# A change to a kernel

A Trainium2 kernel in raw Bass. Each change is traced through the code before it is run; then its result is given, and at the end why.

## The inputs

From the reference program:

~~~python
kernel_name = 'mk_pixart_resid_d2_seqx_r4_68aa6a'
~~~

The reference program's inputs, by name, type and shape:

~~~text
x: float32 [16, 256, 256]
cond_1024: float32 [16, 256]
ctx_1024: float32 [16, 256, 256]
L0_xcond_W: float32 [256, 256]
L0_xcond_U: float32 [256, 256]
L0_ffn_Win: float32 [256, 64]
L0_ffn_bin_: float32 [64]
L0_ffn_W1: float32 [64, 16]
L0_ffn_b1: float32 [64, 16]
L0_ffn_W2: float32 [64, 16]
L0_ffn_b2: float32 [64]
L0_ffn_Wout: float32 [64, 256]
L0_ffn_bout: float32 [256]
L1_xcond_attn1_wq: float32 [256, 1024]
L1_xcond_attn1_wk: float32 [256, 1024]
L1_xcond_attn1_wv: float32 [256, 1024]
L1_xcond_attn1_wo: float32 [1024, 256]
L1_xcond_attn1_bo: float32 [256]
L1_xcond_attn2_wq: float32 [256, 1024]
L1_xcond_attn2_wk: float32 [256, 1024]
L1_xcond_attn2_wv: float32 [256, 1024]
L1_xcond_attn2_wo: float32 [1024, 256]
L1_xcond_attn2_bo: float32 [256]
L1_xcond_ff_w1: float32 [256, 2048]
L1_xcond_ff_b1: float32 [2048]
L1_xcond_ff_w2: float32 [1024, 256]
L1_xcond_ff_b2: float32 [256]
L1_xcond_norm1_w: float32 [256, 512]
L1_xcond_norm1_b: float32 [512]
L1_xcond_norm2_w: float32 [256, 512]
L1_xcond_norm2_b: float32 [512]
L1_xcond_norm3_w: float32 [256, 512]
L1_xcond_norm3_b: float32 [512]
L1_ffn_router_w: float32 [8, 256]
L1_ffn_wg: float32 [8, 256, 1024]
L1_ffn_wu: float32 [8, 256, 1024]
L1_ffn_wd: float32 [8, 1024, 256]
~~~

## The kernel

This version passes the check below. Parts that the changes do not touch are left out, as marked.

~~~python
from contextlib import ExitStack, contextmanager
import concourse.bass as bass
from concourse import mybir
ALU = mybir.AluOpType
ACT = mybir.ActivationFunctionType
AX = mybir.AxisListType
F32 = mybir.dt.float32
F32R = mybir.dt.float32r
U32 = mybir.dt.uint32
BF16 = mybir.dt.bfloat16
P = 128
class Tally:
# ... lines 13 to 22 left out
    before = [(t, t.base, t.n) for t in tallies]
# ... lines 24 to 32 left out
def build(nc, x_in, cond_in, ctx_in, L0W, L0U, Win, bin_, W1, b1, W2, b2, Wout, bout,
          wq1, wk1, wv1, wo1, bo1, wq2, wk2, wv2, wo2, bo2, ffw1, ffb1, ffw2, ffb2,
          n1w, n1b, n2w, n2b, n3w, n3b, router_w, wg, wu, wd, out):
    B, S, D = x_in.shape
    DK = D // P
# ... lines 38 to 45 left out
    DI = wq1.shape[1]
    DH = 64
    HP = DI // P
# ... lines 49 to 62 left out
    CUTS = 2 * HP + NF
# ... lines 64 to 66 left out
    with ExitStack() as ctx:
# ... lines 68 to 71 left out
        bank = [ctx.enter_context(nc.psum_tensor(f"bank{i}", [P, 512], F32)) for i in range(8)]
# ... lines 73 to 207 left out
        def raw_sources(i):
            if i < 2 * HP:
                a, cols = i // HP, slice(i % HP * P, (i % HP + 1) * P)
                return wq_t[a][:, :, cols], wk_t[a][:, :, cols]
            f = i - 2 * HP
# ... lines 213 to 223 left out
        IN_FRONT = [0, 1, 2, 3] + list(range(2 * HP, CUTS))
# ... lines 225 to 565 left out
        ctx_cut = sem("ctx_cut")
# ... lines 567 to 597 left out
        v_done = sem("v_done")
        v_ready = sem("v_ready")
# ... lines 600 to 608 left out
        o_ready = sem("o_ready")
# ... lines 610 to 634 left out
        SL = 4 * HP
        UNITS = GB * NF
        PER = SL + UNITS
        FRESH = [4, 5, 6, 7] + list(range(2 * HP, 3 * HP))
# ... lines 639 to 642 left out
        def fresh_raw(n):
            half = 1 - n % 2
            return flat_tiles(xgs[1] if n < HP else hat)[:, half * 2 * DK * P:(half + 1) * 2 * DK * P]
# ... lines 646 to 661 left out
        def pair_of(N):
            return N // 2
# ... lines 664 to 784 left out
        with nc.Block() as block:
            @block.sync
            def _(sp):
                def load_tile(n):
# ... lines 789 to 799 left out
                    if n in FRESH:
# ... lines 801 to 803 left out
                        elif n == 2 * HP:
                            sp.wait_ge(z_started, 1)
                        elif n == 2 * HP + 1:
# ... lines 807 to 811 left out
                def tile_of(r):
                    return (r // (2 * HP)) * HP + r % HP if r < SL else 2 * HP + (r - SL) % NF
# ... lines 814 to 855 left out
            def _(pool):
# ... lines 857 to 869 left out
                def ctx_lo(g):
                    for k in range(DK):
                        pool.wait_ge(ctx_hi, DK * g + k + 1)
                        pool.tensor_tensor(ctx_p[1][:, k, :], ctxT[:, k, :], as_f32(ctx_p[0][:, k, :]),
                                           ALU.subtract).then_inc(ctx_cut, 1)
# ... lines 875 to 902 left out
                def slots(g):
# ... lines 904 to 912 left out
                    if g == 0:
                        for n in FRESH[1:HP // 2]:
# ... lines 915 to 933 left out
                front_pool(pool)
                pool.wait_ge(setup_small, 16 * SMALL)
                x1_powers(0)
                ctx_lo(0)
                x2_power()
                pool.wait_ge(raw_lo, len(pieces))
                for g in range(G):
                    slots(g)
                power(every)
                routing_iotas(pool)
            @block.scalar
            def _(act):
                def hi_ctx(g):
                    for k in range(DK):
                        act.wait_ge(ctx_saved, DK * g + k + 1)
                        act.activation(ctx_p[0][:, k, :], ctxT[:, k, :], ACT.Copy).then_inc(ctx_hi, 1)
                def turned_x1(g, l):
                    act.wait_ge(x1_turned, 2 * g + l + 1)
                    act.activation(nTB[:, :, l * S:(l + 1) * S], bank[7][:, :].rearrange("p (k n) -> p k n", k=DK),
                                   ACT.Copy).then_inc(x1T_saved, 1)
                def turned_x3(g, k, b):
                    act.wait_ge(x3_turned, DK * g + k + 1)
                    act.activation(nT3[:, k, :], bank[b][:, :], ACT.Copy).then_inc(x3T_saved, 1)
                def save_low(g):
                    act.wait_ge(low_done, g + 1)
                    act.activation(lowT, bank[7][:, 0:S], ACT.Identity, bias=bin2[:, 0:1]).then_inc(low_ready, 1)
                def relus_of(g, js):
                    act.wait_ge(low_ready, g + 1)
                    for j in js:
                        if j >= 4:
                            act.wait_ge(relu_used, INNER * g + j - 3)
                        act.activation(relus[j % 4], lowT, ACT.Relu, scale=small_w[:, 0, j:j + 1],
                                       bias=b1_sb[:, j:j + 1]).then_inc(relu_ready, 1)
                def gelu_of(g, u):
                    if g == 0 and u == 0:
                        act.wait_ge(dve_own, GT * G + 1)
                    n, f = UNITS * g + u + 1, u % NF
                    act.wait_ge(unit_done, n)
                    act.activation(gelu[u % 2], bank[up_bank(u)][:, S:2 * S], ACT.Gelu,
                                   bias=ffb1_sb[:, f + NF:f + NF + 1]).then_inc(gelu_ready, 1)
                def gated_hi_of(g, u):
                    act.wait_ge(gated_sum, UNITS * g + u + 1)
                    act.activation(gated_p[u % RINGS][0], bank[up_bank(u)][:, 0:S], ACT.Copy).then_inc(gated_hi, 1)
                def unit(g, u):
                    gelu_of(g, u)
                    gated_hi_of(g, u)
                def lane_hi(n, l, b):
                    act.wait_ge(modulated, n)
                    act.activation(h_p[0][:, :, l * S:(l + 1) * S], bank[b][:, :].rearrange("p (k n) -> p k n", k=DK),
                                   ACT.Copy).then_inc(h_hi_ready, 1)
                def save_qk(g, s):
                    N, b = SL * g + s, qk_bank(s)
                    act.wait_ge(qk_done, N + 1)
                    act.activation(qk_p[N % 2][0][:, 0:S], b[:, 0:S], ACT.Copy, scale=SCALE)
                    act.activation(qk_p[N % 2][0][:, S:2 * S], b[:, S:2 * S], ACT.Copy).then_inc(qk_hi, 1)
                def exps(g, s, u):
                    N = SL * g + s
                    act.wait_ge(negmax_ready, 2 * N + u + 1)
                    for t in range(BT):
                        last = act.activation(probs[u][:, t, :], bank[u][:, t * S:(t + 1) * S], ACT.Exp,
                                              bias=nmx[:, u, t:t + 1], accum_out=rsum[:, u, t:t + 1])
                    last.then_inc(exp_ready, 1)
                def save_pT(g, s, u):
                    act.wait_ge(pT_done, 2 * (SL * g + s) + u + 1)
                    act.activation(pT[s % 2][u][:, :, :], bank[2 + u][:, :].rearrange("p (k q) -> p k q", k=BT),
                                   ACT.Copy).then_inc(pT_saved, 1)
                def save_v(g, s):
                    act.wait_ge(v_done, (SL - 1) * g + s + 2)
                    act.activation(v_at[(s // 2 + 1) % 2][:, s % 2, :], bank[5][:, 0:2 * P], ACT.Copy).then_inc(v_ready, 1)
                def o_hi(g, s):
                    act.wait_ge(o_done, pair_of(SL * g + s) + 1)
                    act.activation(o_p[0], bank[5][:, :], ACT.Copy).then_inc(o_hi_ready, 1)
                def fresh_hi(n):
                    p, (hi, lo) = fresh_at(n), fresh_parts(n)
                    act.wait_ge(rawt_loaded[p % RT], 32 * (p // RT + 1))
                    act.activation(hi, fresh_raw(n), ACT.Copy).then_inc(cut_hi, 1)
                def slot(g, s):
                    q, j = divmod(s, HP)
                    if turns_busy(s):
                        save_pT(g, s, 0)
# ... lines 1014 to 1020 stand in the diff
                    if q and j == 4:
                        lane_hi(6 * g + 2 + q, lane_of(q - 1), 6 + lane_of(q - 1))
                    if s == 2:
                        lane_hi(6 * g + 2, 1, 7)
                    if g and s in (6, 7):
# ... lines 1026 to 1031 stand in the diff
                        if s in (22, 23):
                            turned_x1(g + 1, s - 22)
                        if s == 24:
                            save_low(g + 1)
                    if s == SL - 1:
                        gated_hi_of(g, 0)
                        gated_hi_of(g, 1)
                        if g < G - 1:
                            relus_of(g + 1, range(6, 8))
                        gelu_of(g, 2)
                    if s % 2:
                        o_hi(g, s)
                    if g == 0 and s + 5 in FRESH and s + 5 > FRESH[0]:
                        fresh_hi(s + 5)
                    if s == SL - 2:
                        act.activation(warm[:, 2 * g:2 * g + 1], ones[:, 0:1], ACT.Gelu)
                        gelu_of(g, 0)
                        gelu_of(g, 1)
                    if s == SL - 1:
                        gated_hi_of(g, 2)
                    if g < G - 1:
                        if s in (25, 26):
                            relus_of(g + 1, range(2 * s - 50, 2 * s - 48))
                        if s in (28, 29):
                            relus_of(g + 1, range(s - 24, s - 23))
                def begin(g):
                    save_qk(g, 0)
                    act.wait_ge(v_done, (SL - 1) * g + 1)
                    act.activation(v_at[0][:, :, :], bank[3][:, :].rearrange("p (t n) -> p t n", t=BT),
                                   ACT.Copy).then_inc(v_ready, 1)
                    exps(g, 0, 0)
                    save_qk(g, 1)
                    exps(g, 0, 1)
                    save_qk(g, 2)
                    if g == 0:
                        fresh_hi(FRESH[0])
                def feed_forward(g, more):
                    for u in range(3, UNITS):
                        gelu_of(g, u)
                        if u == UNITS - 1 and more:
                            act.activation(warm[:, 2 * g + 1:2 * g + 2], ones[:, 0:1], ACT.Exp)
                        gated_hi_of(g, u)
                        if u == 5:
                            lane_hi(6 * g + 6, 1, 7)
                        if more:
                            if u == 3:
                                relus_of(g + 1, range(8, 10))
                            if u == 4:
                                relus_of(g + 1, range(10, 12))
                            if 5 <= u < 9:
                                relus_of(g + 1, range(u + 7, u + 8))
                            if u == 10:
                                hi_ctx(g + 1)
                            if u == 13:
                                lane_hi(6 * g + 7, 0, 4)
                piece_hi = front_act(act)
                for l in two:
                    turned_x1(0, l)
                act.wait_ge(setup_small, 16 * SMALL)
                save_low(0)
                relus_of(0, range(INNER))
                hi_ctx(0)
                for j in range(EARLY + 3, len(pieces)):
                    piece_hi(j)
                lane_hi(1, 0, 4)
                begin(0)
                for g in range(G):
                    for s in range(SL):
                        slot(g, s)
                    feed_forward(g, g < G - 1)
                    if g < G - 1:
                        begin(g + 1)
                    else:
                        act.activation(warm[:, 2 * g + 1:2 * g + 2], ones[:, 0:1], ACT.Exp)
                        turned_x3(g, 0, 2)
                        turned_x3(g, 1, 3)
            @block.tensor
            def _(pe):
                def l0_out(g, l):
                    if l == 0:
# ... lines 1112 to 1159 left out
                    return last
                def turn_lane(l, src, into):
                    turn_one(l, src, into).then_inc(lane_turned, 1)
                def turn_normed(g, q):
                    pe.wait_ge(lane_normed, 4 * g + q + 1)
                    turn_lane(lane_of(q), hat, 6 + lane_of(q))
                def turn_first(g, l, b):
                    pe.wait_ge(first_normed, 2 * g + l + 1)
                    turn_lane(l, ctx_nat, b)
                def route(b):
                    for t in range(GT):
                        for k in range(DK):
                            last = pe.matmul(bank[b][:, t * E:(t + 1) * E], nT3[:, k, t * P:(t + 1) * P], routerT[:, k, :],
                                             start=(k == 0), stop=(k == DK - 1))
                    last.then_inc(logits_done, 1)
                def tile_in(n):
                    if n in FRESH:
                        pe.wait_ge(tile_cut, fresh_at(n) + 1)
                    else:
                        pe.wait_ge(tile_loaded[n % NR], 16 * loads_until(n))
                    return tile_p[n % NR]
                def proj_qk(g, s):
                    q = s // HP
                    a, l, b = q // 2, lane_of(q), qk_bank(s)
                    tile = tile_in(PER * g + s)
                    cols = slice(l * S, (l + 1) * S)
                    for w, src in ((0, h_p), (1, keys[a])):
                        for k in range(DK):
                            for n, (i, j) in enumerate(PASSES):
                                last = pe.matmul(b[:, w * S:(w + 1) * S], tile[i][:, w, k, :],
                                                 src[j][:, k, cols], start=(k == 0 and n == 0),
                                                 stop=(k == DK - 1 and n == 2))
                    last.then_inc(qk_done, 1)
                def proj_v(m, t, b, o):
                    q, pairs = divmod(m, HP // 2)
                    a, at = q // 2, lane_of(q) * S + t * P
                    for k in range(DK):
                        for n, (i, j) in enumerate(PASSES):
                            last = pe.matmul(bank[b][:, o:o + 2 * P], keys[a][i][:, k, at:at + P],
                                             wv_p[a][j][:, k, pairs * 2 * P:(pairs + 1) * 2 * P],
                                             start=(k == 0 and n == 0), stop=(k == DK - 1 and n == 2))
                    return last
                def scores(g, s):
                    N = SL * g + s
                    for t in range(BT):
                        for n, (i, j) in enumerate(PASSES):
                            for u in two:
                                rows = slice(u * DH, (u + 1) * DH)
                                last = pe.matmul(bank[u][:, t * S:(t + 1) * S], qk_p[N % 2][i][rows, t * P:(t + 1) * P],
                                                 qk_p[N % 2][j][rows, S:2 * S], start=(n == 0), stop=(n == 2))
                                if t == BT - 1 and n == 2:
                                    last.then_inc(scores_done, 1)
                def turn_probs(N):
                    for u in two:
                        for k in range(BT):
                            for t in range(BT):
                                last = pe.transpose(bank[2 + u][:, k * S + t * P:k * S + (t + 1) * P],
                                                    probs[u][:, t, k * P:(k + 1) * P], ident[:, :])
                        last.then_inc(pT_done, 1)
                def weigh(s):
                    for k in range(BT):
                        for u in two:
                            o = s % 2 * P + u * DH
                            last = pe.matmul(bank[5][u * DH:(u + 1) * DH, half_of(s)], v_at[s // 2 % 2][:, k, o:o + DH],
                                             pT[s % 2][u][:, k, :], start=(k == 0), stop=(k == BT - 1))
                    if s % 2:
                        last.then_inc(o_done, 1)
                def attend_out(g, s):
                    q, h = divmod(s, HP)
                    a = q // 2
                    pe.wait_ge(o_ready, pair_of(SL * g + s) + 1)
                    for t in range(BT):
                        for n, (part, w) in enumerate(PASSES):
                            last = pe.matmul(bank[6 + lane_of(q)][:, t * D:(t + 1) * D], o_p[part][:, s % 2 * S + t * P:s % 2 * S + (t + 1) * P],
                                             wo_p[a][w][:, h * D:(h + 1) * D], start=(h == 0 and t == 0 and n == 0),
                                             stop=(h == HP - 1 and t == BT - 1 and n == 2), skip_group_check=True)
                    if h == HP - 1:
                        last.then_inc(y_done, 1)
                def h_wait(g, s):
                    q = s // HP
# ... lines 1240 to 1245 stand in the diff
                    if s + 1 < SL:
                        pe.wait_ge(qk_ready, N + 2)
                        pe.wait_ge(exp_ready, 2 * N + 2)
                        scores(g, s + 1)
                    pe.wait_ge(probs_ready, 2 * N + 2)
                    if s == 0:
                        pe.wait_ge(v_ready, (SL - 1) * g + 1)
                    turn_probs(N)
                    if q and j == 3:
                        turn_normed(g, q - 1)
                    if s == 1:
                        turn_first(g, 1, 7)
                    if g and s == 6:
                        pe.wait_ge(x3_normed, g)
                        turn_tiles(pe, ctx_nat, 0, 7).then_inc(x3_turned, 1)
# ... lines 1261 to 1278 stand in the diff
                        if s in (15, 16):
                            l0_out(g + 1, s - 15)
                        if s in (22, 23):
                            turn_x1(g + 1, s - 22)
                        if s == 24:
                            narrow_low(g + 1)
                        if s == 17:
                            pe.wait_ge(x1_added, 2 * g + 4)
                        if s == 25:
                            pe.wait_ge(low_ready, g + 2)
                    if s == SL - 3:
                        pe.wait_ge(qk_ready, N + 3)
                        pe.wait_ge(h_ready, 6 * g + 5)
                        up(g, 0)
                    if s == SL - 1:
                        pe.wait_ge(exp_ready, 2 * SL * (g + 1))
                        up(g, 2)
                    if s % 2:
                        pe.wait_ge(pT_saved, 2 * N + 2)
                        pe.wait_ge(v_ready, (SL - 1) * g + min(s, SL - 3) + 2)
                        weigh(s - 1)
                        weigh(s)
                    elif s:
                        attend_out(g, s - 2)
                        attend_out(g, s - 1)
                    if s == SL - 2:
                        up(g, 1)
                    if g and s == 7:
                        pe.wait_ge(x3T_saved, DK * g)
                        route(7)
                def begin(g):
                    pe.wait_ge(h_ready, 6 * g + 1)
                    proj_qk(g, 0)
                    if g:
                        down(g - 1, UNITS - 1)
                    for t in range(BT):
                        last = proj_v(0, t, 3, t * 2 * P)
                    last.then_inc(v_done, 1)
                    pe.wait_ge(qk_ready, SL * g + 1)
                    scores(g, 0)
                    proj_qk(g, 1)
                    proj_qk(g, 2)
                    pe.wait_ge(x2_scaled, 2 * g + 2)
                    proj_v(1, 0, 5, 0).then_inc(v_done, 1)
                def up(g, u):
                    tile = tile_in(PER * g + SL + u)
                    l = u // NF
                    cols = slice(l * S, (l + 1) * S)
                    for w in (1, 0):
                        for k in range(DK):
                            for n, (i, j) in enumerate(PASSES):
                                last = pe.matmul(bank[up_bank(u)][:, w * S:(w + 1) * S], tile[i][:, w, k, :],
                                                 h_p[j][:, k, cols], start=(k == 0 and n == 0), stop=(k == DK - 1 and n == 2))
                    last.then_inc(unit_done, 1)
                def down(g, u):
                    l, f = divmod(u, NF)
                    pe.wait_ge(gated_ready, UNITS * g + max(u, 1) + 1)
                    for t in range(BT):
                        for n, (i, j) in enumerate(PASSES):
                            last = pe.matmul(bank[6 + l][:, t * D:(t + 1) * D],
                                             gated_p[u % RINGS][i][:, t * P:(t + 1) * P], wff2_p[j][:, f * D:(f + 1) * D],
                                             start=(f == 0 and t == 0 and n == 0),
                                             stop=f == NF - 1 and t == BT - 1 and n == 2, skip_group_check=True)
                    if f == NF - 1:
                        last.then_inc(y_done, 1)
                def feed_forward(g, more):
                    for u in range(3, UNITS):
                        if u == NF:
                            pe.wait_ge(h_ready, 6 * g + 6)
                        up(g, u)
                        if u == 3:
                            attend_out(g, SL - 2)
                            attend_out(g, SL - 1)
                        if more and u == 10:
                            narrow_out(g + 1)
                        if more and u == 13:
                            turn_first(g + 1, 0, 4)
                        down(g, u - 3)
                        if u == 5:
                            turn_normed(g, 3)
# ... lines 1359 to 1385 left out
            def _(dve):
# ... lines 1387 to 1436 left out
                def o_lo(N):
                    dve.wait_ge(o_hi_ready, pair_of(N) + 1)
                    dve.tensor_tensor(o_p[1], bank[5][:, :], as_f32(o_p[0]), ALU.subtract).then_inc(o_ready, 1)
# ... lines 1440 to 1476 left out
                def slot(g, s):
                    N = SL * g + s
                    q, j = divmod(s, HP)
# ... lines 1480 to 1501 left out
                    if g == 0 and s + 4 in FRESH[HP // 2:]:
# ... lines 1503 to 2164 left out
~~~

## The check

Each version is built for the chip and then run in the instruction-level simulator with its race detector on. The run must end, and the outputs must be finite and agree with the reference within bounds. A version can fail by a data race, a semaphore race, a deadlock, NaN or inf, wrong values, a read of memory that it has not written, or a refusal by the build. The simulator fills memory that was never written with NaN and refuses most reads of bytes that still belong to an earlier tile.

## Change 1, to the kernel above

~~~diff
--- before.py
+++ after.py
@@ -1014,7 +1014,7 @@
                     save_pT(g, s, 1)
                     if s + 1 < SL:
                         exps(g, s + 1, 0)
-                    if s + 2 < SL:
+                    if s + 2 < SL and (s % 2 or s == 0):
                         save_v(g, s)
                     if s + 1 < SL:
                         exps(g, s + 1, 1)
@@ -1026,6 +1026,8 @@
                         turned_x3(g - 1, s - 6, 7)
                     if s + 3 < SL:
                         save_qk(g, s + 3)
+                    if s + 2 < SL and s % 2 == 0 and s:
+                        save_v(g, s)
                     if g < G - 1:
                         if s in (13, 14):
                             turned_ctx(act, g + 1, s - 13)
@@ -1240,6 +1242,15 @@
                     pe.wait_ge(h_ready, 6 * g + (1 + q if q < 2 else q + 1))
                     if q == 2:
                         pe.wait_ge(ctx_cut, DK * (g + 1))
+                def value(g, s):
+                    if 0 < s < SL - 2:
+                        if s % 2 == 0:
+                            pe.wait_ge(o_ready, pair_of(SL * g + s))
+                        pe.wait_ge(v_ready, (SL - 1) * g + s + 1)
+                        m = s // 2 + 1
+                        if m == HP:
+                            pe.wait_ge(ctx_cut, DK * (g + 1))
+                        proj_v(m, s % 2, 5, 0).then_inc(v_done, 1)
                 def slot(g, s):
                     N = SL * g + s
                     q, j = divmod(s, HP)
@@ -1261,18 +1272,15 @@
                     if g and s == 7:
                         pe.wait_ge(x3T_saved, DK * (g - 1) + 1)
                         turn_tiles(pe, ctx_nat, 1, 7).then_inc(x3_turned, 1)
-                    if 0 < s < SL - 2:
-                        if s % 2 == 0:
-                            pe.wait_ge(o_ready, pair_of(N))
-                        m = s // 2 + 1
-                        if m == HP:
-                            pe.wait_ge(ctx_cut, DK * (g + 1))
-                        proj_v(m, s % 2, 5, 0).then_inc(v_done, 1)
+                    if s % 2:
+                        value(g, s)
                     if s + 3 < SL:
                         pe.wait_ge(qk_ready, N + 3)
                         if (s + 3) % HP == 0:
                             h_wait(g, s + 3)
                         proj_qk(g, s + 3)
+                    if s % 2 == 0:
+                        value(g, s)
                     if g < G - 1:
                         if s in (13, 14):
                             turn_ctx(pe, g + 1, s - 13)
~~~

### Trace

1. Hunks in order.
 - ACT `slot`: the early `save_v(g, s)` now runs only for odd s or s == 0 (reads bank[5] columns 0:256, writes `v_at`, increments `v_ready`).
 - ACT `slot`: for even s > 0 with s + 2 < SL, `save_v(g, s)` runs after `save_qk(g, s + 3)`.
 - PE: new helper `value(g, s)` holds the old projection plus a new wait `pe.wait_ge(v_ready, (SL - 1) * g + s + 1)`.
 - PE `slot`: odd s calls `value` at the old place; even s calls it after `proj_qk(g, s + 3)`.

2. Size and coverage. The literals (`s in (28, 29)`, `range(2 * s - 50, ...)`) and `SL = 4 * HP` are consistent with HP = 8, SL = 32. `save_v` runs for s = 0 (early), 1 (early), 2 (late), 3 (early), ..., 28 (late), 29 (early); s = 30 and 31 are excluded by both conditions. `value` runs for 1..29. Per g there are 30 saves plus the one in `begin`, so `v_ready` gains 31 = SL - 1. `v_done` gains 1 + 1 in `begin` plus 29, also 31. Order on each queue is still ascending in s, so every count names the same event as before.

3. Does the new wait name the right save? With g = 0, `value(1)` waits for 2: the `begin` save and `save_v(0)`. `value(2)` waits for 3, reached by `save_v(1)`. `value(29)` waits for 30, reached by `save_v(28)`. Thus each projection overwrites bank[5] columns 0:256 only after the previous reader has finished, by an increment attached to that reader. For g = 1 the base is 31 and the shape repeats.

4. Is that wait needed, and does it cover the moved save? Before the change, `exp_ready` for `exps(s, u=1)` came after `save_v(s-1)` on ACT. An even save now follows that exponential, so `exp_ready` no longer proves it. The odd projection at s = 3 would meet the late `save_v(2)`, but `v_ready >= 4` is exactly that save. No race there.

5. Bank 5 against the attention output. At odd s, `weigh(s - 1)` and `weigh(s)` follow `pe.wait_ge(v_ready, (SL - 1) * g + min(s, SL - 3) + 2)`; for s = 3 that is 5, so `save_v(3)` is done. At s = 31 it asks for 31, the `save_v(29)` count. For even s, `value` keeps `o_ready >= pair_of(N)`: s = 2 needs pair 0, incremented by DVE's `o_lo` after it read bank[5] and after `o_hi_ready`. Both readers are finished, and ACT and DVE do not read the bank together, since `o_lo` waits for `o_hi_ready`. The Trainium skill's PSUM page treats two engines on one bank and quadrant as a collision, and these waits separate every pair seen.

6. Does the late save overwrite `v_at` too early, or leave it unfilled? `save_v(2)` writes `v_at[0][:, 0, :]`, last read by `weigh(0)` and `weigh(1)` in PE slot 1. It waits for `v_done` of `value(2)`, which is issued after them; the TensorE page says matmuls complete in program order. The next reader, `weigh(2)` in slot 3, waits for `v_ready` 5. Both directions are ordered.

7. Can the new order lock up? PE slot 3, `value(3)`, needs `save_v(2)`; ACT reaches that after `save_qk(5)`, which needs `qk_done` of `proj_qk(5)`, issued in PE slot 2 before `value(2)`. Then `save_v(2)` needs `value(2)`, also slot 2. Nothing in that chain needs PE slot 3's later work. Immediately after `value(3)` PE would wait on `qk_ready` N + 3, which needs `save_qk(5)` anyway, so only the save itself is newly in the path.

8. Special slots. At s = 12, 20 and 28, ACT's `lane_hi` (j == 4) precedes the save and depends on `turn_normed` from the previous PE slot. At s = 6, `turned_x3` depends on a turn issued before `value(6)`. At 14, 22 and 24, `turned_ctx`, `turned_x1` and `save_low` come after the save, and PE's turns come after `value` too. No inversion appears. The DVE lines between are left out, but their inputs from PE and ACT are not put behind a later consumer.

9. Operands read later by even projections. `value(14)` has m = 8 = HP and keeps the `ctx_cut` wait; `value(12)` is the last even use of `keys[0]`, now after `proj_qk(15)`. The buffer behind `keys` is left out. `h_wait` fires only at odd s (5, 13, 21), so it stays clear of the swapped even order.

10. Weighing: the riskiest access is the odd `value(s)` overwriting bank[5] while the delayed even `save_v(s - 1)` reads it. It is closed by `pe.wait_ge(v_ready, (SL - 1) * g + s + 1)`. No fault remains in the printed lines; the residue is unseen DVE and `keys` code. The forecast is a pass.

Verdict before the run: it passes the check (chance of passing: 90 in 100).

### Result

The version passed the check. It also gave the right result on a Trainium2 chip.

## Why change 1 passed

A near version failed with a data race:

~~~text
PsumBankConflict: PSUM bank conflict (core 0): PE WRITE(bank5) and the earlier Activation READ(bank5) both use PSUM bank 5, partitions 0-31, and nothing orders them: the earlier instruction is Activation instruction #145 and engine PE is only synchronized with Activation instructions through #141.
Prior Instruction I-1992 : ACT Activation wait:S[v_done]>=4 out=[dt.float32@arena_set+1024:[[6144, 128], [1, 256]]] in=[dt.float32@bank5_set:[[512, 128], [1, 256]], 0, 1, 0] func=ActivationFunctionType.Copy  update:S[v_ready]++1
[cut]
~~~

From that version to this one:

~~~diff
--- before.py
+++ after.py
@@ -1247,4 +1247,5 @@
                         if s % 2 == 0:
                             pe.wait_ge(o_ready, pair_of(SL * g + s))
+                        pe.wait_ge(v_ready, (SL - 1) * g + s + 1)
                         m = s // 2 + 1
                         if m == HP:
~~~

The weak place is the odd projection into `bank[5]` columns 0:256. Formerly ACT issued `save_v(g, s)` before `exps(g, s + 1, 1)`, so PE's `pe.wait_ge(exp_ready, 2 * N + 2)` in the next slot also proved that the save had finished reading the bank. The change moves even saves (s > 0) behind `save_qk(g, s + 3)`, after that exponential, so this proof is gone for odd projections.

What replaces it is `pe.wait_ge(v_ready, (SL - 1) * g + s + 1)`. For g = 0, s = 3 it asks for 4: the `begin` save and saves 0, 1 and 2. The increment sits on the save itself, so the read has ended before PE writes.

The near version differs only by lacking that line. Its message names an ACT read of bank 5 waiting on `S[v_done]>=4`; with `v_done` asked at `(SL - 1) * g + s + 2`, that is `save_v(0, 2)`. PE was synchronized only through ACT #141, the read being #145. The writing PE instruction is not named; it is likely `value(0, 3)`.

The rule, that two engines must not use one bank and quadrant unordered, comes from the message and from the Trainium skill's PSUM page. The chip gave the right result in its own run.

The trace in hindsight. Steps 3 and 4 decided it: the trace saw that `exp_ready` no longer covers the even save and that `v_ready >= 4` does, the pair the near version's message points to.

Step 6 is false in "The next reader, `weigh(2)` in slot 3, waits for `v_ready` 5". `weigh(2)` reads `v_at[2 // 2 % 2]`, which is `v_at[1]`; `save_v(2)` fills `v_at[0]`. Its next reader is `weigh(4)` in slot 5, whose wait asks for 7. The ordering conclusion survives.

Steps 8 and 9 rested partly on left-out DVE and `keys` lines, and HP = 8 in step 2 was inferred. The simulator pass settles those doubts for the checker, and the chip's right result is separate evidence.

To carry over. When a PSUM read is moved later on its engine's queue, find the semaphore that used to prove it finished, check whether that increment now comes before the read, and look for a wait on the read's own increment ahead of the next write to that bank.
